# A change to a kernel

A Trainium2 kernel in Tile. Each change is traced through the code before it is run; then its result is given, and at the end why.

## The inputs

From the reference program:

~~~python
kernel_name = 'mk_decoder_preln_d2_seqx_r4_ab9c46'
~~~

The reference program's inputs, by name, type and shape:

~~~text
x: float32 [2, 1024, 256]
ctx_1024: float32 [2, 64, 256]
mask_SxS2_ik0: int32 [1024, 64]
L0_attn_W_in: float32 [512, 256]
L0_attn_W_dt: float32 [16, 256]
L0_attn_b_dt: float32 [16]
L0_attn_W_B: float32 [1024, 256]
L0_attn_W_C: float32 [1024, 256]
L0_attn_W_out: float32 [256, 256]
L0_attn_A_log: float32 [16]
L0_xattn_Wq: float32 [256, 256]
L0_xattn_bq: float32 [256]
L0_xattn_Wk: float32 [256, 256]
L0_xattn_bk: float32 [256]
L0_xattn_Wv: float32 [256, 256]
L0_xattn_bv: float32 [256]
L0_xattn_Wo: float32 [256, 256]
L0_xattn_bo: float32 [256]
L0_ffn_kernel: bfloat16 [256, 256]
L0_ffn_input_scale: float32 [1]
L0_ffn_kernel_scale: float32 [1]
L0_ffn_bias: bfloat16 [256]
L1_attn_Wq: float32 [256, 1024]
L1_attn_Wkv: float32 [256, 2048]
L1_attn_Wout: float32 [1024, 256]
L1_attn_b_out: float32 [256]
L1_attn_pos_emb: float32 [64, 64]
L1_xattn_w_q: float32 [256, 1024]
L1_xattn_w_k: float32 [256, 1024]
L1_xattn_w_v: float32 [256, 1024]
L1_xattn_out_w: float32 [256, 1024]
L1_xattn_out_b: float32 [256]
L1_ffn_w1: float32 [8, 256, 704]
L1_ffn_w3: float32 [8, 256, 704]
L1_ffn_w2: float32 [8, 704, 256]
~~~

## The kernel

This version passes the check below. Parts that the changes do not touch are left out, as marked.

~~~python
from contextlib import ExitStack
import concourse.bass as bass
import concourse.tile as tile
from concourse import mybir
from concourse.bass import ds
from concourse._compat import with_exitstack
F32 = mybir.dt.float32
BF16 = mybir.dt.bfloat16
I32 = mybir.dt.int32
AF = mybir.ActivationFunctionType
ALU = mybir.AluOpType
AX = mybir.AxisListType
PSUM = bass.MemoryType.PSUM
P = 128
B, S, D = 2, 1024, 256
NT = S // P
TT = B * NT
H = 16
# ... lines 19 to 32 stand in the diff
def rep(ap, n):
    p, a = ap.shape
    return ap.unsqueeze(1).to_broadcast([p, n, a])
@with_exitstack
def tile_decoder(ctx: ExitStack, tc: tile.TileContext, g: dict, out: bass.AP):
    nc = tc.nc
    V, A, G, PE = nc.vector, nc.scalar, nc.gpsimd, nc.tensor
    cpool = ctx.enter_context(tc.tile_pool(name="const", bufs=1))
    spool = ctx.enter_context(tc.tile_pool(name="small", bufs=2))
    def load(pool, name, shape, src, dtype=F32, eng=None):
        t = pool.tile(shape, dtype, tag=name, name=name)
        (eng or nc.sync).dma_start(t[:], src)
        return t
    def kxn(ap):
        return ap.rearrange("(c p) n -> p c n", p=P)
    cst = load(cpool, "cst", [P, C_ALL], g["const"])
    ident = cst[:, C_ID : C_ID + P]
    rev = cst[:, C_REV : C_REV + P]
# ... lines 51 to 57 stand in the diff
        load(cpool, f"x{i}", [P, D], g["x"][i // NT, (i % NT) * P : (i % NT + 1) * P, :])
        for i in range(TT)
    ]
    turn = [0]
    def evac(out_ap, in_ap):
        turn[0] ^= 1
        if turn[0]:
            A.copy(out_ap, in_ap)
        else:
            V.tensor_copy(out_ap, in_ap)
    def mm(out_ap, lhsT, rhs, start=True, stop=True):
        PE.matmul(out_ap, lhsT, rhs, start=start, stop=stop)
    def ln_stats(tiles):
        n = len(tiles)
        mv = spool.tile([P, TT, 2], F32, tag="ln_mv", name="ln_mv")
        for i, x in enumerate(tiles):
            st = spool.tile([P, 6], F32, tag="ln_st", name="ln_st")
            V.bn_stats(st[:], x[:])
            V.bn_aggr(mv[:, i, :], st[:])
        v = spool.tile([P, TT], F32, tag="ln_v", name="ln_v")
        r = spool.tile([P, TT], F32, tag="ln_r", name="ln_r")
        u = spool.tile([P, TT], F32, tag="ln_u", name="ln_u")
        v, r, u = v[:, :n], r[:, :n], u[:, :n]
        V.tensor_scalar(v, mv[:, :n, 1], EPS, None, ALU.add)
        A.activation(u, v, AF.Sqrt)
        V.reciprocal(r, u)
        V.tensor_tensor(u, r, r, ALU.mult)
        V.tensor_tensor(u, u, v, ALU.mult)
        V.tensor_scalar(u, u, -0.5, 1.5, ALU.mult, ALU.add)
        V.tensor_tensor(r, r, u, ALU.mult)
        return mv, r
    def ln_apply(out_ap, x, mv, r, i):
        V.tensor_scalar(out_ap, x[:], mv[:, i, 0:1], r[:, i : i + 1], ALU.subtract, ALU.mult)
    def ln_transposed(tiles, xT, pspool, ps_tag, xTrev=None):
        n = len(tiles)
        mv, r = ln_stats(tiles)
        for i, x in enumerate(tiles):
            xn = spool.tile([P, D], F32, tag="ln_xn", name="ln_xn")
            ln_apply(xn[:], x, mv, r, i)
            ps = pspool.tile([P, 2, P], F32, tag=ps_tag, name="ln_ps")
            for c in range(2):
                PE.transpose(ps[:, c, :], xn[:, c * P : (c + 1) * P], ident)
            evac(xT[:, :, i * P : (i + 1) * P], ps[:])
            if xTrev is not None:
                ps = pspool.tile([P, 2, P], F32, tag=ps_tag, name="ln_ps")
                for c in range(2):
                    mm(ps[:, c, :], xn[:, c * P : (c + 1) * P], rev)
                evac(xTrev[:, :, (n - 1 - i) * P : (n - i) * P], ps[:])
    ahead = {}
    def load_ahead(wp, cp):
        def get(name, *args, pool=wp, **kw):
            ahead[name] = load(pool, name, *args, **kw)
        for w, q in (("q", nc.sync), ("k", nc.scalar), ("v", nc.sync), ("o", nc.scalar)):
            get(f"w{w}", [P, 2, D], kxn(g[f"x0_W{w}"]), eng=q)
        get("bq", [P, 2], g["x0_bq"])
        get("bk", [P, 2], g["x0_bk"])
        get("bv", [P, D], g["x0_bv"].to_broadcast([P, D]))
        get("bo", [P, D], g["x0_bo"].to_broadcast([P, D]))
        get("kern", [P, 2, D], kxn(g["f0_kernel"]), dtype=BF16)
        get("fbias", [P, D], g["f0_bias"].to_broadcast([P, D]), dtype=BF16)
        sc = ahead["fsc"] = wp.tile([P, 2], F32, tag="fsc", name="fsc")
        nc.sync.dma_start(sc[:, 0:1], g["f0_sin"].to_broadcast([P, 1]))
        nc.sync.dma_start(sc[:, 1:2], g["f0_sk"].to_broadcast([P, 1]))
        get("c_wq", [P, 2, 1024], kxn(g["c_Wq"]), pool=cp)
        get("c_wkv", [P, 2, 2048], kxn(g["c_Wkv"]), eng=nc.scalar, pool=cp)
        get("c_wo", [P, 8, D], kxn(g["c_Wout"]), pool=cp)
        get("c_bo", [P, D], g["c_bout"].to_broadcast([P, D]), pool=cp)
        pos = ahead["pos"] = cp.tile([P, TMAX], F32, tag="pos", name="pos")
        nc.sync.dma_start(pos[0:64, :], g["c_pos"])
        nc.sync.dma_start(pos[64:128, :], g["c_pos"])
    def load_expert(wp, e):
        wg = load(wp, "wg", [P, 2, FF], kxn(g["e_w1"][e]))
        wu = load(wp, "wu", [P, 2, FF], kxn(g["e_w3"][e]), eng=nc.scalar)
        wd = wp.tile([P, NF, D], F32, tag="wd", name="wd")
# ... lines 132 to 135 left out
    def mamba(prefetch):
        with ExitStack() as es:
            wp = es.enter_context(tc.tile_pool(name="m_w", bufs=1))
            w1 = es.enter_context(tc.tile_pool(name="m_1", bufs=1))
            w2 = es.enter_context(tc.tile_pool(name="m_2", bufs=2))
            psb = es.enter_context(tc.tile_pool(name="m_psb", bufs=1, space=PSUM))
            pss = es.enter_context(tc.tile_pool(name="m_pss", bufs=4, space=PSUM))
            psy = es.enter_context(tc.tile_pool(name="m_psy", bufs=1, space=PSUM))
            wdt = load(wp, "wdt", [P, 2, H], kxn(g["W_dtT"]))
            wB = load(wp, "wB", [P, 2, H * HD], kxn(g["W_BT"]))
            wC = load(wp, "wC", [P, 2, H * HD], kxn(g["W_CT"]), eng=nc.scalar)
            win = load(wp, "win", [P, 2, 2 * D], kxn(g["W_inT"]))
            wout = load(wp, "wout", [P, 2, D], kxn(g["W_outT"]), eng=nc.scalar)
            bdt = load(wp, "bdt", [P, H], g["b_dt"].to_broadcast([P, H]))
            alog = load(wp, "alog", [P, H], g["A_log"].to_broadcast([P, H]))
            aexp = wp.tile([P, H], F32, tag="aexp", name="aexp")
            A.activation(aexp[:], alog[:], AF.Exp)
            for b in range(B):
                tiles = xs[b * NT : (b + 1) * NT]
                xT = w1.tile([P, 2, S], F32, tag="xT", name="m_xT", bufs=2)
                ln_transposed(tiles, xT, pss, "ps")
                dt = w2.tile([P, NT, H], F32, tag="dt", name="dt")
                Ad = w2.tile([P, NT, H], F32, tag="Ad", name="Ad")
                dps = pss.tile([P, NT, H], F32, tag="ps", name="dps")
                for j in range(NT):
                    for c in range(2):
                        mm(dps[:, j, :], xT[:, c, j * P : (j + 1) * P], wdt[:, c, :], c == 0, c == 1)
                raw = w2.tile([P, NT, H], F32, tag="raw", name="raw")
                V.tensor_tensor(raw[:], dps[:], rep(bdt[:], NT), ALU.add)
                e = w2.tile([P, NT, H], F32, tag="sp_e", name="sp_e")
                V.scalar_tensor_tensor(e[:], raw[:], -1.0, raw[:], ALU.mult, ALU.max)
                A.activation(e[:], e[:], AF.Exp, scale=-1.0)
                u = w2.tile([P, NT, H], F32, tag="sp_u", name="sp_u")
                V.tensor_scalar(u[:], e[:], 2.0, None, ALU.add)
                V.reciprocal(u[:], u[:])
                V.tensor_tensor(u[:], u[:], e[:], ALU.mult)
                z = w2.tile([P, NT, H], F32, tag="sp_z", name="sp_z")
                V.tensor_tensor(z[:], u[:], u[:], ALU.mult)
                V.tensor_scalar(e[:], z[:], 1.0 / 17, None, ALU.mult)
                for k in (15, 13, 11, 9, 7, 5, 3):
                    V.scalar_tensor_tensor(e[:], e[:], 1.0 / k, z[:], ALU.add, ALU.mult)
                V.scalar_tensor_tensor(e[:], e[:], 1.0, u[:], ALU.add, ALU.mult)
                V.tensor_scalar(e[:], e[:], 2.0, None, ALU.mult)
                V.scalar_tensor_tensor(dt[:], raw[:], 0.0, e[:], ALU.max, ALU.add)
                V.scalar_tensor_tensor(Ad[:], dt[:], -1.0, rep(aexp[:], NT), ALU.mult, ALU.mult)
                st = w2.tile([P, 8, 32], F32, tag="st", name="st")
# ... lines 182 to 189 left out
                            ps = pss.tile([P, 512], F32, tag="ps", name="bc_ps")
# ... lines 191 to 197 left out
    def mamba_chunk(ti, j, jj, xT, BT, CT, dt, Ad, st, wB, win, wout, w2, psb, pss, psy):
# ... lines 199 to 201 left out
        xz = pss.tile([P, 512], F32, tag="ps", name="xz")
        for c in range(2):
            mm(xz[:], xT[:, c, tok], win[:, c, :], c == 0, c == 1)
        X = w2.tile([P, H, 16], F32, tag="X", name="X")
# ... lines 206 to 209 left out
        bps = psb.tile([P, 1024], F32, tag="big", name="bps")
# ... lines 211 to 215 left out
        cps = pss.tile([P, 3, H], F32, tag="ps", name="cps")
# ... lines 217 to 227 left out
        yps = psy.tile([P, 2, D], F32, tag="y", name="yps")
        for p in range(8):
            mm(yps[:, 1, p * 32 : (p + 1) * 32], CT[:, p, loc], st[:, p, :])
        for q in range(4):
            heads = range(8 * (q // 2) + q % 2, 8 * (q // 2) + 8, 2)
            r0 = 64 * (q % 2)
            TA = w2.tile([P, 4, P], F32, tag="TA", name="TA")
            G.tensor_tensor(TA[:], rep(gt, 4), bc(a[:, heads.start : heads.stop : 2], P), ALU.mult)
            lps = pss.tile([P, 4, P], F32, tag="ps", name="lps")
            gps = pss.tile([P, 4, P], F32, tag="ps", name="gps")
# ... lines 238 to 260 left out
        tps = pss.tile([P, 2, P], F32, tag="ps", name="tps")
        for c in range(2):
            PE.transpose(tps[:, c, :], yf[:, c * P : (c + 1) * P], ident)
        yT = w2.tile([P, 2, P], F32, tag="yT", name="yT")
        evac(yT[:], tps[:])
        ops = pss.tile([P, D], F32, tag="ps", name="ops")
# ... lines 267 to 273 left out
        ps = pspool.tile([P, 2, P], F32, tag=tag, name="ctx_ps")
# ... lines 275 to 281 left out
    def softmax64(ssb, scale, pool):
        mx = pool.tile([P, H], F32, tag="mx", name="mx")
# ... lines 284 to 286 left out
        sm = pool.tile([P, H], F32, tag="sm", name="sm")
# ... lines 288 to 290 left out
    def attn_transposed(ssb, pool, pspool, tag):
        sf = ssb[:].rearrange("p h k -> p (h k)")
        aT = pool.tile([P, 8, P], F32, tag="aT", name="aT")
        for q in range(2):
            ps = pspool.tile([P, 4, P], F32, tag=tag, name="aT_ps")
            for i in range(4):
                p = 4 * q + i
                PE.transpose(ps[:, i, :], sf[:, p * P : (p + 1) * P], ident)
            evac(aT[:, 4 * q : 4 * q + 4, :], ps[:])
        return aT
    def xattn0():
        with ExitStack() as es:
            wp = es.enter_context(tc.tile_pool(name="a_w", bufs=1))
            w2 = es.enter_context(tc.tile_pool(name="a_2", bufs=2))
            psb = es.enter_context(tc.tile_pool(name="a_psb", bufs=2, space=PSUM))
            pss = es.enter_context(tc.tile_pool(name="a_pss", bufs=4, space=PSUM))
            wq, wk, wv, wo, bq, bk, bv, bo = (ahead[n] for n in ("wq", "wk", "wv", "wo", "bq", "bk", "bv", "bo"))
            cT, cT2 = ctx_transposed(wp, pss, "ps")
            kT = wp.tile([P, 2, P], F32, tag="kT", name="kT")
            for f in range(2):
                ps = pss.tile([P, P], F32, tag="ps", name="k_ps")
                for c in range(2):
                    mm(ps[:], wk[:, c, f * P : (f + 1) * P], cT[:, c, :], c == 0, c == 1)
                A.activation(kT[:, f, :], ps[:], AF.Identity, bias=bk[:, f : f + 1])
            for b in range(B):
                Kbd = w2.tile([P, 2, 8, S2], F32, tag="Kbd", name="Kbd")
                for f in range(2):
                    V.tensor_tensor(Kbd[:, f], rep(kT[:, f, b * S2 : (b + 1) * S2], 8), bc(h8, S2), ALU.mult)
                ps = pss.tile([P, D], F32, tag="ps", name="v_ps")
                for c in range(2):
                    mm(ps[:], cT2[:, c, b].rearrange("p i k -> p (i k)"), wv[:, c, :], c == 0, c == 1)
                v2 = w2.tile([P, D], F32, tag="v2", name="v2")
                V.tensor_tensor(v2[:], ps[:], bv[:], ALU.add)
# ... lines 324 to 327 left out
                xT = w2.tile([P, 2, S], F32, tag="xT", name="a_xT")
                ln_transposed(xs[b * NT : (b + 1) * NT], xT, pss, "ps")
                for half in range(2):
                    qT = w2.tile([P, 2, 512], F32, tag="qT", name="qT")
                    for f in range(2):
                        ps = pss.tile([P, 512], F32, tag="ps", name="q_ps")
                        for c in range(2):
                            mm(ps[:], wq[:, c, f * P : (f + 1) * P], xT[:, c, half * 512 : (half + 1) * 512], c == 0, c == 1)
                        A.activation(qT[:, f, :], ps[:], AF.Identity, bias=bq[:, f : f + 1])
                    for jj in range(4):
                        x = xs[b * NT + half * 4 + jj]
                        sps = psb.tile([P, H, S2], F32, tag="big", name="sps")
                        for f in range(2):
                            mm(sps[:, 8 * f : 8 * f + 8, :], qT[:, f, jj * P : (jj + 1) * P], Kbd[:, f])
                        ssb = w2.tile([P, H, S2], F32, tag="ssb", name="ssb")
                        evac(ssb[:], sps[:])
                        softmax64(ssb, 0.25, w2)
                        aT = attn_transposed(ssb, w2, pss, "ps")
                        yps = pss.tile([P, 2, P], F32, tag="ps", name="ay_ps")
                        for p in range(8):
                            r0 = 32 * (p % 4)
                            mm(yps[r0 : r0 + 32, p // 4, :], Vbd[:, p].rearrange("p i d -> p (i d)"), aT[:, p, :])
                        yT = w2.tile([P, 2, P], F32, tag="yT", name="ayT")
                        evac(yT[:], yps[:])
                        ops = pss.tile([P, D], F32, tag="ps", name="ao_ps")
                        for c in range(2):
                            mm(ops[:], yT[:, c, :], wo[:, c, :], c == 0, c == 1)
                        o = w2.tile([P, D], F32, tag="o", name="ao")
                        V.tensor_tensor(o[:], ops[:], bo[:], ALU.add)
                        V.tensor_tensor(x[:], x[:], o[:], ALU.add)
    def ffn0():
        with ExitStack() as es:
            wp = es.enter_context(tc.tile_pool(name="f_w", bufs=1))
            w2 = es.enter_context(tc.tile_pool(name="f_2", bufs=2))
            pss = es.enter_context(tc.tile_pool(name="f_pss", bufs=2, space=PSUM))
            kern, bias, sc = (ahead[n] for n in ("kern", "fbias", "fsc"))
            idb = wp.tile([P, P], BF16, tag="idb", name="idb")
            V.tensor_copy(idb[:], ident)
            prod = wp.tile([P, 1], F32, tag="prod", name="prod")
            V.tensor_tensor(prod[:], sc[:, 0:1], sc[:, 1:2], ALU.mult)
            def scalar(name):
                return wp.tile([P, 2], F32, tag=name, name=name)
            r0, rh, sh, sl, er, rl = (scalar(f"rc{i}") for i in range(6))
            V.reciprocal(r0[:], sc[:])
            for dst, src in ((rh, r0), (sh, sc)):
                V.tensor_scalar(dst[:].bitcast(I32), src[:].bitcast(I32), -4096, None, ALU.bitwise_and)
            V.tensor_tensor(sl[:], sc[:], sh[:], ALU.subtract)
            V.tensor_tensor(er[:], sh[:], rh[:], ALU.mult)
            V.tensor_scalar(er[:], er[:], -1.0, 1.0, ALU.mult, ALU.add)
            V.tensor_tensor(sl[:], sl[:], rh[:], ALU.mult)
            V.tensor_tensor(er[:], er[:], sl[:], ALU.subtract)
            V.tensor_tensor(rl[:], er[:], r0[:], ALU.mult)
            def quantize(dst, src, which, n):
                q = w2.tile([P, 1024], F32, tag="qz_q", name="qz_q")[:, :n]
                e = w2.tile([P, 1024], F32, tag="qz_e", name="qz_e")[:, :n]
                w = slice(which, which + 1)
                V.tensor_scalar(e, src, rl[:, w], None, ALU.mult)
                V.scalar_tensor_tensor(q, src, rh[:, w], e, ALU.mult, ALU.add)
                V.tensor_scalar(e.bitcast(I32), q.bitcast(I32), 0x7F800000, None, ALU.bitwise_and)
                V.tensor_scalar(e, e, 2.0**-6, 1.5 * 2.0**20, ALU.max, ALU.mult)
                V.tensor_tensor(q, q, e, ALU.add)
                V.tensor_tensor(q, q, e, ALU.subtract)
                V.scalar_tensor_tensor(e, q, -1.0, q, ALU.mult, ALU.max)
                V.tensor_scalar(e, e, 448.0, 3.0e38, ALU.is_gt, ALU.mult)
                V.tensor_scalar(e, e, 3.0e38, None, ALU.mult)
                V.tensor_tensor(q, q, e, ALU.add)
                V.tensor_tensor(dst, q, e, ALU.subtract)
            kq = wp.tile([P, 2, D], BF16, tag="kq", name="kq")
            quantize(kq[:].rearrange("p c n -> p (c n)"), kern[:].rearrange("p c n -> p (c n)"), 1, 512)
            mv, r = ln_stats(xs)
            for q4 in range(TT // 4):
                xb = w2.tile([P, 4, D], BF16, tag="xb", name="xb")
                for i in range(4):
                    ln_apply(xb[:, i, :], xs[4 * q4 + i], mv, r, 4 * q4 + i)
                xq = w2.tile([P, 4, D], BF16, tag="xq", name="xq")
                quantize(xq[:].rearrange("p c n -> p (c n)"), xb[:].rearrange("p c n -> p (c n)"), 0, 1024)
                for i in range(4):
                    x = xs[4 * q4 + i]
                    tps = pss.tile([P, 2, P], BF16, tag="t", name="f_tps")
                    for c in range(2):
                        PE.transpose(tps[:, c, :], xq[:, i, c * P : (c + 1) * P], idb[:])
                    xqT = w2.tile([P, 2, P], BF16, tag="xqT", name="xqT")
                    evac(xqT[:], tps[:])
                    ops = pss.tile([P, D], F32, tag="o", name="f_ops")
                    for c in range(2):
                        mm(ops[:], xqT[:, c, :], kq[:, c, :], c == 0, c == 1)
                    yb = w2.tile([P, D], BF16, tag="yb", name="yb")
                    V.tensor_scalar(yb[:], ops[:], prod[:], None, ALU.mult)
# ... lines 416 to 571 stand in the diff
            w1 = es.enter_context(tc.tile_pool(name="d_1", bufs=1))
            w2 = es.enter_context(tc.tile_pool(name="d_2", bufs=2))
            psb = es.enter_context(tc.tile_pool(name="d_psb", bufs=2, space=PSUM))
            pss = es.enter_context(tc.tile_pool(name="d_pss", bufs=4, space=PSUM))
            wq = load(wp, "d_wq", [P, 2, 1024], kxn(g["x1_wq"]))
            wk = load(wp, "d_wk", [P, 2, 1024], kxn(g["x1_wk"]), eng=nc.scalar)
            wv = load(wp, "d_wv", [P, 2, 1024], kxn(g["x1_wv"]))
            wo = load(wp, "d_wo", [P, 8, D], kxn(g["x1_owT"]), eng=nc.scalar)
            bo = load(wp, "d_bo", [P, D], g["x1_ob"].to_broadcast([P, D]))
            mi = load(wp, "d_mi", [P, NT, S2], g["mask"].rearrange("(j p) k -> p j k", p=P), dtype=I32)
            mb = wp.tile([P, NT, S2], F32, tag="d_mb", name="d_mb")
            V.tensor_scalar(mb[:], mi[:], 0.0, -1.0e9, ALU.is_equal, ALU.mult)
            cT, cT2 = ctx_transposed(wp, pss, "ps")
            kT = wp.tile([P, 8, P], F32, tag="d_kT", name="d_kT")
            for p in range(8):
                ps = pss.tile([P, P], F32, tag="ps", name="dk_ps")
                for c in range(2):
                    mm(ps[:], wk[:, c, p * P : (p + 1) * P], cT[:, c, :], c == 0, c == 1)
                evac(kT[:, p, :], ps[:])
            for b in range(B):
                Kbd = w2.tile([P, 8, 2, S2], F32, tag="d_Kbd", name="d_Kbd")
                Vbd = w2.tile([P, 8, 2, HD], F32, tag="d_Vbd", name="d_Vbd")
                vps = psb.tile([P, 1024], F32, tag="big", name="dv_ps")
                for n in range(2):
                    for c in range(2):
                        mm(vps[:, n * 512 : (n + 1) * 512], cT2[:, c, b].rearrange("p i k -> p (i k)"),
                           wv[:, c, n * 512 : (n + 1) * 512], c == 0, c == 1)
                v4 = vps[:].rearrange("p (q i d) -> p q i d", i=2, d=HD)
                for i in range(2):
                    V.tensor_scalar(Kbd[:, :, i, :], kT[:, :, b * S2 : (b + 1) * S2], h2[:, i : i + 1], None, ALU.mult)
                    V.tensor_scalar(Vbd[:, :, i, :], v4[:, :, i, :], h2[:, i : i + 1], None, ALU.mult)
                if b == B - 1:
                    prefetch()
                xT = w2.tile([P, 2, S], F32, tag="xT", name="d_xT")
                ln_transposed(xs[b * NT : (b + 1) * NT], xT, pss, "ps")
                for half in range(2):
                    qT = w1.tile([P, 8, 512], F32, tag="d_qT", name="d_qT", bufs=2)
                    for p in range(8):
                        ps = pss.tile([P, 512], F32, tag="ps", name="dq_ps")
                        for c in range(2):
                            mm(ps[:], wq[:, c, p * P : (p + 1) * P], xT[:, c, half * 512 : (half + 1) * 512], c == 0, c == 1)
                        evac(qT[:, p, :], ps[:])
                    for jj in range(4):
                        j = half * 4 + jj
                        x = xs[b * NT + j]
                        sps = psb.tile([P, H, S2], F32, tag="big", name="d_sps")
                        for p in range(8):
                            mm(sps[:, 2 * p : 2 * p + 2, :], qT[:, p, jj * P : (jj + 1) * P], Kbd[:, p])
                        ssb = w2.tile([P, H, S2], F32, tag="ssb", name="d_ssb")
                        V.scalar_tensor_tensor(ssb[:], sps[:], 0.125, rep(mb[:, j, :], H), ALU.mult, ALU.add)
                        softmax64(ssb, 1.0, w2)
                        aT = attn_transposed(ssb, w2, pss, "ps")
                        yT = w2.tile([P, 8, P], F32, tag="yT", name="d_yT")
                        for q in range(2):
                            yps = pss.tile([P, 4, P], F32, tag="ps", name="dy_ps")
                            for i in range(4):
                                p = 4 * q + i
                                mm(yps[:, i, :], Vbd[:, p].rearrange("p i d -> p (i d)"), aT[:, p, :])
                            evac(yT[:, 4 * q : 4 * q + 4, :], yps[:])
                        ops = pss.tile([P, D], F32, tag="ps", name="do_ps")
                        for p in range(8):
                            mm(ops[:], yT[:, p, :], wo[:, p, :], p == 0, p == 7)
                        o = w2.tile([P, D], F32, tag="o", name="d_o")
                        V.tensor_tensor(o[:], ops[:], bo[:], ALU.add)
                        V.tensor_tensor(x[:], x[:], o[:], ALU.add)
    def moe(ep, loaded):
        with ExitStack() as es:
            w1 = es.enter_context(tc.tile_pool(name="e_1", bufs=1))
            w2 = es.enter_context(tc.tile_pool(name="e_2", bufs=2))
            pss = es.enter_context(tc.tile_pool(name="e_pss", bufs=4, space=PSUM))
            pso = es.enter_context(tc.tile_pool(name="e_pso", bufs=2, space=PSUM))
            order = [xs[b * NT + e] for e in range(NE) for b in range(B)]
            xT = w1.tile([P, 2, B * S], F32, tag="e_xT", name="e_xT")
            ln_transposed(order, xT, pss, "ps")
            for e in range(NE):
                wg, wu, wd = loaded.pop(0)
                if e + len(loaded) + 1 < NE:
                    loaded.append(load_expert(ep, e + len(loaded) + 1))
                hT = w2.tile([P, NF, B * P], F32, tag="hT", name="hT")
                xe = xT[:, :, e * B * P : (e + 1) * B * P]
                for f in range(NF):
                    fs = min(P, FF - f * P)
                    ps = pss.tile([P, 2, B * P], F32, tag="ps", name="e_ps")
                    for i, w in enumerate((wg, wu)):
                        for c in range(2):
                            mm(ps[0:fs, i, :], w[:, c, f * P : f * P + fs], xe[:, c, :], c == 0, c == 1)
                    sg = w2.tile([P, B * P], F32, tag="sg", name="sg")
                    A.activation(sg[0:fs, :], ps[0:fs, 0, :], AF.Sigmoid)
                    V.tensor_tensor(sg[0:fs, :], sg[0:fs, :], ps[0:fs, 0, :], ALU.mult)
                    V.tensor_tensor(hT[0:fs, f, :], sg[0:fs, :], ps[0:fs, 1, :], ALU.mult)
                for b in range(B):
                    x = xs[b * NT + e]
                    ops = pso.tile([P, D], F32, tag="o", name="e_ops")
                    for f in range(NF):
                        fs = min(P, FF - f * P)
                        mm(ops[:], hT[0:fs, f, b * P : (b + 1) * P], wd[0:fs, f, :], f == 0, f == NF - 1)
                    o = w2.tile([P, D], F32, tag="e_o", name="e_o")
                    V.tensor_tensor(o[:], x[:], ops[:], ALU.add)
                    nc.sync.dma_start(out[b, e * P : (e + 1) * P, :], o[:])
    with tc.tile_pool(name="ahead_c", bufs=1) as cp:
        with tc.tile_pool(name="ahead", bufs=1) as wp:
            mamba(lambda: load_ahead(wp, cp))
            xattn0()
            ffn0()
        cope()
    with tc.tile_pool(name="e_w", bufs=3) as ep:
        loaded = []
        xattn1(lambda: loaded.extend(load_expert(ep, e) for e in range(2)))
        moe(ep, loaded)
def constants():
    import numpy as np
    i = np.arange(P)
    c = np.zeros((P, C_ALL), np.float32)
    c[:, C_ID : C_ID + P] = i[:, None] == i[None, :]
    c[:, C_REV : C_REV + P] = i[:, None] == P - 1 - i[None, :]
# ... lines 687 to 693 stand in the diff
def kernel(**inputs):
    import numpy as np
    import concourse.bacc as bacc
    from concourse.bass_utils import run_bass_kernel_spmd as run
    a = {k: np.asarray(v) for k, v in inputs.items()}
    T = np.transpose
    laid = {
        "const": constants(),
        "x": a["x"],
        "ctx": a["ctx_1024"],
        "mask": a["mask_SxS2_ik0"],
        "W_inT": T(a["L0_attn_W_in"]),
        "W_dtT": T(a["L0_attn_W_dt"]),
        "b_dt": a["L0_attn_b_dt"].reshape(1, -1),
        "W_BT": T(a["L0_attn_W_B"]),
        "W_CT": T(a["L0_attn_W_C"]),
        "W_outT": T(a["L0_attn_W_out"]),
        "A_log": a["L0_attn_A_log"].reshape(1, -1),
        "x0_Wq": a["L0_xattn_Wq"],
        "x0_bq": T(a["L0_xattn_bq"].reshape(2, P)),
        "x0_Wk": a["L0_xattn_Wk"],
        "x0_bk": T(a["L0_xattn_bk"].reshape(2, P)),
        "x0_Wv": a["L0_xattn_Wv"],
        "x0_bv": a["L0_xattn_bv"].reshape(1, -1),
        "x0_Wo": a["L0_xattn_Wo"],
        "x0_bo": a["L0_xattn_bo"].reshape(1, -1),
        "f0_kernel": a["L0_ffn_kernel"],
        "f0_sin": a["L0_ffn_input_scale"].reshape(1, 1),
# ... lines 722 to 731 left out
        "x1_owT": T(a["L1_xattn_out_w"]),
# ... lines 733 to 739 left out
    for name, v in laid.items():
        v = np.ascontiguousarray(v)
        arrays[f"in_{name}"] = v
        g[name] = nc.dram_tensor(f"in_{name}", v.shape, mybir.dt.from_np(v.dtype), kind="ExternalInput").ap()
    out = nc.dram_tensor("out_x", (B, S, D), F32, kind="ExternalOutput").ap()
# ... lines 745 to 748 left out
~~~

## The check

Each version is built for the chip and then run in the instruction-level simulator with its race detector on. The run must end, and the outputs must be finite and agree with the reference within bounds. A version can fail by a data race, a semaphore race, a deadlock, NaN or inf, wrong values, a read of memory that it has not written, or a refusal by the build. The simulator fills memory that was never written with NaN and refuses most reads of bytes that still belong to an earlier tile. Tile gives a tile its slot at its first write; tiles of one tag take their slots in the order in which the code first writes them, while other ready work may be reordered; a deadlock over slots is found when the kernel is built. The race detector takes semaphore waits and drains, with what follows from them, as order. Queue order serves between TensorE's matmuls and transposes, except in the row-tile case below; on another engine it does not order a compute instruction's write after an earlier compute instruction's read, whatever the distance. It also counts as data races, when nothing orders them, two engines on one PSUM bank and 32-partition quadrant, reads included; two matmuls from different row tiles of one tiling mode into one bank and quadrant; and two Pool instructions in which different Q7 cores both read or both write the same 16 partitions, the cores being counted from each operand's start partition. A wait on an engine's compute instruction covers its earlier compute instructions. Most reads of SBUF or PSUM bytes last written under another tensor's name are refused, padding included.

## Change 1, to the kernel above

~~~diff
--- before.py
+++ after.py
@@ -19,14 +19,18 @@
 S2 = 64
 HD = 64
 TMAX = 64
-CH = 160
+CF = 288
+CHK = 8
+NCH = CF // CHK
+NTAB = TMAX + CHK + 1
+MAGIC = 8388608.0
 FF = 704
 NE = 8
 NF = (FF + P - 1) // P
 EPS = 1e-5
 C_ID, C_REV, C_LE, C_GT, C_ONE = 0, 128, 256, 384, 512
-C_T1, C_H8, C_H2 = 640, 704, 712
-C_ALL = 714
+C_NEG, C_H8, C_H2 = 640, 656, 664
+C_ALL = 666
 def bc(ap, n):
     shape = list(ap.shape) + [n]
     return ap.unsqueeze(len(shape) - 1).to_broadcast(shape)
@@ -51,7 +55,7 @@
     le = cst[:, C_LE : C_LE + P]
     gt = cst[:, C_GT : C_GT + P]
     ones = cst[:, C_ONE : C_ONE + P]
-    t1c = cst[:, C_T1 : C_T1 + TMAX]
+    negc = cst[:, C_NEG : C_NEG + 16]
     h8 = cst[:, C_H8 : C_H8 + 8]
     h2 = cst[:, C_H2 : C_H2 + 2]
     xs = [
@@ -416,156 +420,207 @@
                     V.tensor_tensor(yb[:], yb[:], bias[:], ALU.add)
                     V.tensor_tensor(x[:], x[:], yb[:], ALU.add)
     def cope():
+        save = nc.dram_tensor("x_save", (TT, P, D), F32, kind="Internal").ap()
+        flags = cpool.tile([P, 64, 4], F32, tag="c_flags", name="c_flags")
+        fi = cpool.tile([1, 1], I32, tag="c_fi", name="c_fi")
+        for i, x in enumerate(xs):
+            nc.sync.dma_start(save[i], x[:])
+        cope_pass([(0, CF)], flags, fi)
+        n = nc.values_load(fi[0:1, 0:1], min_val=0, max_val=1)
+        with tc.If(n > 0):
+            for i, x in enumerate(xs):
+                nc.sync.dma_start(x[:], save[i])
+            cope_pass([(c, min(c + CF, S)) for c in range(0, S, CF)], None, None)
+    def cope_pass(blocks, flags, fi):
         with ExitStack() as es:
             wp = es.enter_context(tc.tile_pool(name="c_w", bufs=1))
             w1 = es.enter_context(tc.tile_pool(name="c_1", bufs=1))
             w2 = es.enter_context(tc.tile_pool(name="c_2", bufs=2))
             w3 = es.enter_context(tc.tile_pool(name="c_3", bufs=3))
-            psb = es.enter_context(tc.tile_pool(name="c_psb", bufs=2, space=PSUM))
-            psc = es.enter_context(tc.tile_pool(name="c_psc", bufs=1, space=PSUM))
-            pss = es.enter_context(tc.tile_pool(name="c_pss", bufs=2, space=PSUM))
+            psc = es.enter_context(tc.tile_pool(name="c_psc", bufs=2, space=PSUM))
+            pss = es.enter_context(tc.tile_pool(name="c_pss", bufs=4, space=PSUM))
             wq, wkv, wo, bo, pos = (ahead[n] for n in ("c_wq", "c_wkv", "c_wo", "c_bo", "pos"))
+            cols_in = blocks[-1][1]
             pd = wp.tile([P, TMAX], F32, tag="pd", name="pd")
-            V.tensor_tensor(pd[:, 0 : TMAX - 1], pos[:, 1:TMAX], pos[:, 0 : TMAX - 1], ALU.subtract)
+            V.tensor_tensor(pd[:, 0 : TMAX - 1], pos[:, 0 : TMAX - 1],
+                            pos[:, TMAX - 1 : TMAX].to_broadcast([P, TMAX - 1]), ALU.subtract)
             V.tensor_copy(pd[:, TMAX - 1 : TMAX], pos[:, TMAX - 1 : TMAX])
-            pm = wp.tile([P, CH], F32, tag="pm", name="pm")
-            G.memset(pm[:], 0.0)
-            V.tensor_tensor(pm[:, 0 : TMAX - 2], pos[:, TMAX - 1 : TMAX].to_broadcast([P, TMAX - 2]),
-                            pos[:, 1 : TMAX - 1], ALU.subtract)
-            def scores(b, h, half, qT, kT):
-                r0 = 64 * (h % 2)
-                rows = slice(r0, r0 + 64)
-                Pt = w2.tile([P, 4, S], F32, tag="P", name="P")
+            def scores(gi, half, rows, qT, kT):
+                Pt = w2.tile([P, 4, cols_in], F32, tag="P", name="P")
                 St = w2.tile([P, 4, S], F32, tag="S", name="S")
                 eps = pss.tile([P, 4, TMAX], F32, tag="ps", name="eps")
                 for u in range(4):
                     c0 = half * 512 + u * P
                     mm(eps[:, u, :], qT[rows, c0 : c0 + P], pd[rows, :])
-                dE = w2.tile([P, 4, TMAX], F32, tag="dE", name="dE")
-                V.tensor_copy(dE[:], eps[:])
+                E = w2.tile([P, 4, NTAB], F32, tag="E", name="E")
+                E63 = w2.tile([P, 4], F32, tag="E63", name="E63")
+                A.copy(E[:, :, 0 : TMAX - 1], eps[:, :, 0 : TMAX - 1])
+                A.copy(E63[:], eps[:, :, TMAX - 1])
+                G.memset(E[:, :, TMAX - 1 : NTAB], 0.0)
                 for u in range(4):
                     c0 = half * 512 + u * P
-                    ps = psb.tile([P, S], F32, tag="big", name="sim_ps")
                     for n in range(2):
-                        mm(ps[:, n * 512 : (n + 1) * 512], qT[rows, c0 : c0 + P], kT[rows, n * 512 : (n + 1) * 512])
-                    A.activation(Pt[:, u, :], ps[:], AF.Sigmoid, scale=0.125)
-                    V.tensor_scalar(St[:, u, :], ps[:], 0.125, dE[:, u, TMAX - 1 : TMAX], ALU.mult, ALU.add)
+                        ps = pss.tile([P, 512], F32, tag="ps", name="sim_ps")
+                        mm(ps[:], qT[rows, c0 : c0 + P], kT[rows, n * 512 : (n + 1) * 512])
+                        w = min(cols_in - n * 512, 512)
+                        if w > 0:
+                            A.activation(Pt[:, u, n * 512 : n * 512 + w], ps[:, 0:w], AF.Sigmoid, scale=0.125)
+                        A.activation(St[:, u, n * 512 : (n + 1) * 512], ps[:], AF.Identity,
+                                     bias=E63[:, u : u + 1], scale=0.125)
                 for u in range(4):
                     V.tensor_tensor_scan(Pt[:, u, :], Pt[:, u, :], Pt[:, u, :], 0.0, ALU.add, ALU.bypass)
-                fl = w2.tile([P, 4], F32, tag="fl", name="fl")
-                V.tensor_scalar(fl[:], Pt[:, :, CH], float(TMAX - 1), None, ALU.is_lt)
-                fps = pss.tile([1, 4], F32, tag="ps", name="fps")
-                mm(fps[:], ones[:, 0:1], fl[:])
-                fs = w2.tile([1, 1], F32, tag="fs", name="fs")
-                V.tensor_reduce(fs[:], fps[:], AX.X, ALU.add)
-                fi = w2.tile([1, 1], I32, tag="fi", name="fi")
-                V.tensor_scalar(fi[:], fs[:], 0.5, float(TMAX - 1), ALU.is_gt, ALU.mult)
-                return dict(b=b, h=h, half=half, qT=qT, P=Pt, S=St, dE=dE, fi=fi)
-            def encode(k):
-                rows = slice(64 * (k["h"] % 2), 64 * (k["h"] % 2) + 64)
+                if flags is not None:
+                    V.tensor_scalar(flags[:, gi, :], Pt[:, :, cols_in - 1], float(TMAX - 1), None, ALU.is_lt)
+                return dict(half=half, rows=rows, P=Pt, S=St, E=E)
+            def encode(k, u0, c0, c1):
+                nch = (c1 - c0) // CHK
+                Pb = k["P"][:, u0 : u0 + 2, c0:c1].rearrange("p u (c r) -> p u c r", r=CHK)
+                st = w2.tile([P, 2, nch], F32, tag="st", name="st")
+                lo = 1 if c0 == 0 else 0
+                if lo:
+                    G.memset(st[:, :, 0:1], 0.5)
+                V.tensor_scalar(st[:, :, lo:nch], k["P"][:, u0 : u0 + 2, c0 + lo * CHK - 1 : c1 - 1 : CHK],
+                                0.5, TMAX - 0.75, ALU.max, ALU.min)
+                V.tensor_scalar(st[:], st[:], -0.5, MAGIC, ALU.add, ALU.add)
+                k0 = w2.tile([P, 2, nch], F32, tag="k0", name="k0")
+                V.tensor_scalar(k0[:], st[:], -MAGIC, None, ALU.add)
+                mk = w2.tile([P, 6, 2, nch], I32, tag="mk", name="mk")
+                for i in range(6):
+                    V.tensor_scalar(mk[:, i, :, 0:nch], st[:].bitcast(I32), 32 >> i, None, ALU.bitwise_and)
+                b = w2.tile([P, 2, nch, CHK], F32, tag="b", name="b")
+                G.tensor_tensor(b[:], Pb, bc(k0[:], CHK), ALU.subtract)
+                T = w2.tile([P, 2, nch, 41], F32, tag="T", name="T")
+                E = k["E"][:, u0 : u0 + 2, :]
+                def table(a, n):
+                    return E[:, :, a : a + n].unsqueeze(2).to_broadcast([P, 2, nch, n])
+                G.tensor_copy(T[:], table(0, 41))
+                for i in range(6):
+                    sh = 32 >> i
+                    n = CHK + 2 + sh - 1
+                    f = -(-sh // CHK) if c0 == 0 else 0
+                    src = table(32, n)[:, :, f:nch, :] if i == 0 else T[:, :, f:nch, sh : sh + n]
+                    V.copy_predicated(T[:, :, f:nch, 0:n], bc(mk[:, i, :, f:nch], n), src)
+                s = w2.tile([P, 2, nch, CHK + 1], F32, tag="s", name="s")
+                V.tensor_tensor(s[:], T[:, :, 0:nch, 1 : CHK + 2], T[:, :, 0:nch, 0 : CHK + 1], ALU.subtract)
                 cps = psc.tile([P, 2, 512], F32, tag="corr", name="corr")
-                cv = [cps[:, n, 0 : 2 * CH].rearrange("p (u r) -> p u r", u=2) for n in range(2)]
-                for t in range(TMAX - 1):
-                    w = CH - t
-                    r = w3.tile([P, 4, CH], F32, tag="r", name="r")
-                    c = w2.tile([P, 4, CH], F32, tag="c", name="c")
-                    A.activation(r[:, :, 0:w], k["P"][:, :, t:CH], AF.Relu, bias=t1c[:, t : t + 1], scale=-1.0)
-                    V.scalar_tensor_tensor(c[:, :, 0:w], r[:, :, 0:w], 1.0, bc(k["dE"][:, :, t], w), ALU.min, ALU.mult)
-                    for n in range(2):
-                        mm(cv[n][:, :, t:CH], ident, c[:, 2 * n : 2 * n + 2, 0:w], t == 0, False)
-                for u in range(4):
-                    c0 = k["half"] * 512 + u * P
-                    mm(cv[u // 2][:, u % 2, :], k["qT"][rows, c0 : c0 + P], pm[rows, :], False, u % 2 == 1)
-                for n in range(2):
-                    s = k["S"][:, 2 * n : 2 * n + 2, 0:CH]
-                    V.tensor_tensor(s, s, cv[n], ALU.subtract)
-            def encode_rest(k):
-                n = nc.values_load(k["fi"][0:1, 0:1], min_val=0, max_val=TMAX - 1)
-                with tc.For_i(0, n, 3) as t0:
-                    tb = w1.tile([P, 3], F32, tag="tb", name="tb")
-                    V.tensor_copy(tb[:], t1c[:, ds(t0, 3)])
-                    de = w1.tile([P, 4, 3], F32, tag="de", name="de")
-                    V.tensor_copy(de[:], k["dE"][:, :, ds(t0, 3)])
-                    for i in range(3):
-                        for u in range(4):
-                            r = w1.tile([P, S - CH], F32, tag="rr", name="rr")
-                            A.activation(r[:], k["P"][:, u, CH:S], AF.Relu, bias=tb[:, i : i + 1], scale=-1.0)
-                            V.tensor_scalar(r[:], r[:], 1.0, de[:, u, i : i + 1], ALU.min, ALU.mult)
-                            s = k["S"][:, u, CH:S]
-                            V.tensor_tensor(s, s, r[:], ALU.subtract)
+                cv = [cps[:, u, 0 : c1 - c0].rearrange("p (c r) -> p c r", r=CHK) for u in range(2)]
+                for u in range(2):
+                    mm(cv[u], ident, T[:, u, 0:nch, 0:1].to_broadcast([P, nch, CHK]), True, False)
+                for m in range(CHK + 1):
+                    f = max(m - 1, 0)
+                    w = CHK - f
+                    r = w3.tile([P, 2, nch, CHK], F32, tag="r", name="r")
+                    c = w3.tile([P, 2, nch, CHK], F32, tag="c", name="c")
+                    A.activation(r[:, :, 0:nch, 0:w], b[:, :, 0:nch, f:CHK], AF.Relu, bias=negc[:, m : m + 1])
+                    V.scalar_tensor_tensor(c[:, :, 0:nch, 0:w], r[:, :, 0:nch, 0:w], 1.0,
+                                           bc(s[:, :, 0:nch, m], w), ALU.min, ALU.mult)
+                    for u in range(2):
+                        mm(cv[u][:, :, f:CHK], ident, c[:, u, 0:nch, 0:w], False, m == CHK)
+                sv = k["S"][:, u0 : u0 + 2, c0:c1]
+                V.tensor_tensor(sv, sv, cps[:, :, 0 : c1 - c0], ALU.add)
             def attend(k, v, yT):
-                h, half = k["h"], k["half"]
-                r0 = 64 * (h % 2)
+                half, rows = k["half"], k["rows"]
                 mx = w2.tile([P, 4], F32, tag="cmx", name="cmx")
                 sm = w2.tile([P, 4], F32, tag="csm", name="csm")
                 V.tensor_reduce(mx[:], k["S"][:], AX.X, ALU.max, negate=True)
-                dg = w2.tile([P, 4, P], F32, tag="dg", name="dg")
                 for u in range(4):
-                    A.activation(k["S"][:, u, :], k["S"][:, u, :], AF.Exp, bias=mx[:, u : u + 1], accum_out=sm[:, u : u + 1])
+                    su = k["S"][:, u, :]
+                    A.activation(su, su, AF.Exp, bias=mx[:, u : u + 1], accum_out=sm[:, u : u + 1])
                 V.reciprocal(sm[:], sm[:])
                 for u in range(4):
-                    V.tensor_scalar(dg[:, u, :], ident, sm[:, u : u + 1], None, ALU.mult)
-                aT = w1.tile([P, NT, 512], F32, tag="caT", name="caT")
+                    su = k["S"][:, u, :]
+                    G.tensor_scalar(su, su, sm[:, u : u + 1], 1.0, ALU.mult, ALU.mult)
+                yps = pss.tile([P, 512], F32, tag="ps", name="cy_ps")
                 for j in range(NT):
                     ps = pss.tile([P, 4, P], F32, tag="ps", name="caT_ps")
                     for u in range(4):
-                        mm(ps[:, u, :], k["S"][:, u, j * P : (j + 1) * P], dg[:, u, :])
-                    evac(aT[:, j, :], ps[:].rearrange("p u i -> p (u i)"))
-                yps = pss.tile([P, 512], F32, tag="ps", name="cy_ps")
-                for j in range(NT):
-                    mm(yps[r0 : r0 + 64, :], v[:, j, r0 : r0 + 64], aT[:, j, :], j == 0, j == NT - 1)
-                evac(yT[r0 : r0 + 64, half * 512 : (half + 1) * 512], yps[r0 : r0 + 64, :])
-            def project_out(b, pair, yT):
+                        PE.transpose(ps[:, u, :], k["S"][:, u, j * P : (j + 1) * P], ident)
+                    aT = w3.tile([P, 512], F32, tag="caT", name="caT")
+                    A.copy(aT[:], ps[:].rearrange("p u i -> p (u i)"))
+                    mm(yps[rows, :], v[:, j, rows], aT[:], j == 0, j == NT - 1)
+                evac(yT[rows, half * 512 : (half + 1) * 512], yps[rows, :])
+            def project_out(b, wo_p, yT):
                 for j in range(NT):
                     x = xs[b * NT + j]
                     ps = pss.tile([P, D], F32, tag="ps", name="co_ps")
-                    mm(ps[:], yT[:, j * P : (j + 1) * P], wo[:, pair, :])
+                    mm(ps[:], yT[:, j * P : (j + 1) * P], wo_p)
                     V.tensor_tensor(x[:], x[:], ps[:], ALU.add)
-            def project_in(pair, xT, xR):
-                cols = slice(pair * P, (pair + 1) * P)
+            def project_in(wq_p, wk_p, wv_p, xT, xR):
                 qT = w2.tile([P, S], F32, tag="cqT", name="cqT")
                 kT = w2.tile([P, S], F32, tag="ckT", name="ckT")
                 v = w2.tile([P, NT, P], F32, tag="cv", name="cv")
-                for dst, w, c0, src in ((qT, wq, 0, xT), (kT, wkv, 0, xR)):
+                for dst, w, src in ((qT, wq_p, xT), (kT, wk_p, xR)):
                     for n in range(2):
                         ps = pss.tile([P, 512], F32, tag="ps", name="cp_ps")
                         for c in range(2):
-                            mm(ps[:], w[:, c, cols], src[:, c, n * 512 : (n + 1) * 512], c == 0, c == 1)
+                            mm(ps[:], w(c), src[:, c, n * 512 : (n + 1) * 512], c == 0, c == 1)
                         evac(dst[:, n * 512 : (n + 1) * 512], ps[:])
                 for n in range(2):
                     ps = pss.tile([P, 4, P], F32, tag="ps", name="cv_ps")
                     for i in range(4):
                         j = 4 * n + i
                         for c in range(2):
-                            mm(ps[:, i, :], xR[:, c, j * P : (j + 1) * P], wkv[:, c, 1024 + pair * P : 1024 + (pair + 1) * P], c == 0, c == 1)
+                            mm(ps[:, i, :], xR[:, c, j * P : (j + 1) * P], wv_p(c), c == 0, c == 1)
                     evac(v[:, 4 * n : 4 * n + 4, :], ps[:])
                 return qT, kT, v
-            def groups():
-                for b in range(B):
-                    xT = w1.tile([P, 2, S], F32, tag="cxT", name="cxT")
-                    xR = w1.tile([P, 2, S], F32, tag="cxR", name="cxR")
-                    tiles = xs[b * NT : (b + 1) * NT]
-                    ln_transposed(tiles, xT, pss, "ps", xR)
-                    for x in tiles:
-                        V.tensor_tensor(x[:], x[:], bo[:], ALU.add)
-                    for pair in range(8):
-                        qT, kT, v = project_in(pair, xT, xR)
-                        yT = w2.tile([P, S], F32, tag="cyT", name="cyT")
-                        for i in range(4):
-                            k = scores(b, 2 * pair + i // 2, i % 2, qT, kT)
-                            yield k, v, yT, pair, i == 3
-            def finish(k, v, yT, pair, last):
-                encode(k)
-                encode_rest(k)
+            def one_pair(b, pair, xT, xR):
+                def cut(name, w, first):
+                    if isinstance(pair, int):
+                        return lambda c: w[:, c, pair * P + first : (pair + 1) * P + first]
+                    t = w1.tile([P, 2, P], F32, tag=name, name=name)
+                    V.tensor_copy(t[:], w[:, :, ds(pair * P + first, P)])
+                    return lambda c: t[:, c, :]
+                if isinstance(pair, int):
+                    wo_p = wo[:, pair, :]
+                else:
+                    wo_p = wo[:].rearrange("p q n -> p (q n)")[:, ds(pair * D, D)]
+                qT, kT, v = project_in(cut("pq", wq, 0), cut("pk", wkv, 0), cut("pv", wkv, 1024), xT, xR)
+                yT = w2.tile([P, S], F32, tag="cyT", name="cyT")
+                for i in range(4):
+                    r0 = 64 * (i // 2)
+                    gi = 32 * b + 4 * pair + i if isinstance(pair, int) else None
+                    k = scores(gi, i % 2, slice(r0, r0 + 64), qT, kT)
+                    yield k, v, yT, wo_p, b, i == 3
+            def finish(k, v, yT, wo_p, b, last):
+                for c0, c1 in blocks:
+                    for u0 in (0, 2):
+                        encode(k, u0, c0, c1)
                 attend(k, v, yT)
                 if last:
-                    project_out(k["b"], pair, yT)
-            before = None
-            for this in groups():
-                if before is not None:
-                    finish(*before)
-                before = this
-            finish(*before)
+                    project_out(b, wo_p, yT)
+            def ahead_by_one(groups):
+                before = None
+                for this in groups:
+                    if before is not None:
+                        finish(*before)
+                    before = this
+                finish(*before)
+            def batch(b):
+                xT = w1.tile([P, 2, S], F32, tag="cxT", name="cxT")
+                xR = w1.tile([P, 2, S], F32, tag="cxR", name="cxR")
+                tiles = xs[b * NT : (b + 1) * NT]
+                ln_transposed(tiles, xT, pss, "ps", xR)
+                for x in tiles:
+                    V.tensor_tensor(x[:], x[:], bo[:], ALU.add)
+                return xT, xR
+            if flags is not None:
+                def all_groups():
+                    for b in range(B):
+                        xT, xR = batch(b)
+                        for pair in range(8):
+                            yield from one_pair(b, pair, xT, xR)
+                ahead_by_one(all_groups())
+                fl = w2.tile([P, 1], F32, tag="fl", name="fl")
+                V.tensor_reduce(fl[:], flags[:].rearrange("p g u -> p (g u)"), AX.X, ALU.add)
+                fps = pss.tile([1, 1], F32, tag="ps", name="fps")
+                mm(fps[:], ones[:, 0:1], fl[:])
+                V.tensor_scalar(fi[:], fps[:], 0.5, None, ALU.is_gt)
+            else:
+                for b in range(B):
+                    xT, xR = batch(b)
+                    with tc.For_i(0, 8, 1) as pair:
+                        for group in one_pair(b, pair, xT, xR):
+                            finish(*group)
     def xattn1(prefetch):
         with ExitStack() as es:
             wp = es.enter_context(tc.tile_pool(name="d_w", bufs=1))
@@ -687,7 +742,7 @@
     c[:, C_LE : C_LE + P] = i[:, None] <= i[None, :]
     c[:, C_GT : C_GT + P] = i[:, None] > i[None, :]
     c[:, C_ONE : C_ONE + P] = 1.0
-    c[:, C_T1 : C_T1 + TMAX] = np.arange(1, TMAX + 1)
+    c[:, C_NEG : C_NEG + 16] = -np.arange(16)
     c[:, C_H8 : C_H8 + 8] = i[:, None] // 16 == np.arange(8)
     c[:, C_H2 : C_H2 + 2] = i[:, None] // 64 == np.arange(2)
     return c
~~~

### Trace

1. The hunks, in the diff's order.
   - Constants: `CH=160` goes; `CF=288`, `CHK=8`, `NTAB=73`, `MAGIC` come. Columns `C_NEG` (16) replace `C_T1` (64), so `C_ALL` is 666.
   - `negc` replaces `t1c`.
   - `cope` gains DRAM `x_save`, `cpool` tiles `c_flags` [P,64,4] and `c_fi`, a first pass over `[(0, CF)]`, and under `tc.If(n > 0)` a second pass over four blocks.
   - `cope_pass`: PSUM becomes `psc` bufs=2 and `pss` bufs=4, and `psb` goes. `pd` is redefined. Tags `E`, `E63`, `st`, `k0`, `mk`, `b`, `T`, `s` are new in `c_2`; `c` and `caT` move to `c_3`; `pq`, `pk`, `pv` are new in `c_1`; `dE`, `dg`, `rr`, `tb`, `de`, `pm` go.
   - `constants()` fills `C_NEG`.

2. Constants. `C_NEG=640`, 16 wide, ends at 656 = `C_H8`; 8 more gives 664 = `C_H2`; 2 more gives 666. `negc[:, m]` with m up to 8 lies inside 16 columns, and `-np.arange(16)` fills it. This agrees throughout.

3. PSUM. `corr` is [P,2,512] F32 = 4 KiB = 2 banks, times 2 bufs = 4. `ps` holds at most one bank, times 4 = 4. The total is 8 banks of 8. `attend` holds `cy_ps` while `caT_ps` rotates: the fourth `caT_ps` needs the slot of an earlier one, which its `A.copy` into `aT` frees. No cycle over slots arises.

4. Does the table indexing stay in bounds? For i=0, sh=32, n=8+2+31=41; `table(32, 41)` ends at 73 = `NTAB`. For i=1, sh=16, n=25, the source ends at 41 = width of `T`. For i=5, sh=1, n=10, it ends at 11. Then `s` reads `T` 0..9, exactly the last n. For c0=0, chunks below `f` are left at their unshifted values; a chunk c has k0 at most 8c, so bit sh needs c ≥ ceil(sh/8) = `f`. In bounds and consistent.

5. Are `st` and `E` fully written? In block (0,288), nch=36 and lo=1; the source slice 7:287:8 holds 35 elements for `st[:, :, 1:36]`, and `G.memset(st[:, :, 0:1], 0.5)` fills element 0. In block (288,576), 287:575:8 gives 36. The last block, (864,1024), has nch = 160/8 = 20 and 863:1023:8 gives 20. `E` columns 0..62 come from `A.copy`, and 63..72 from the memset. Nothing is left unwritten.

6. Flags: gi = 32b+4·pair+i runs from 0 to 63, so every slice of `flags` is written in the first pass before `V.tensor_reduce(fl[:], flags...)`. `fi` is written by VectorE as I32 before `values_load`.

7. GpSimd operands: `b`, `T`, `k0`, `E`, `S`, `Pt`, `st` and `sm` are all SBUF tiles. `E` is filled from PSUM by ScalarE, not by Pool. The rule that Pool cannot reach PSUM is kept.

8. SBUF space. The second pass has `cols_in = blocks[-1][1]` = `min(864 + 288, 1024)` = 1024, so `Pt` returns to [P,4,1024], while the new tables stay alongside it. Bytes per partition, second pass:
   - `P` 16384×2 = 32768; `S` 32768.
   - `cqT`, `ckT`, `cv`, `cyT`: 4096×2 each = 32768.
   - `cxT` + `cxR`: 8192 each = 16384. Subtotal 114688.
   - `T`: 2·36·41·4 = 11808, ×2 = 23616. Subtotal 138304.
   - `st`, `k0`: 288×2 each = 1152. `mk`: 1728×2 = 3456. `b`: 2304×2 = 4608. `s`: 2592×2 = 5184. Subtotal 152704.
   - `r`, `c`: 2304×3 each = 13824. `caT`: 2048×3 = 6144. Subtotal 172672.
   - `E`: 1168×2 = 2336. `E63`, `cmx`, `csm`: 32×2 each = 192. `pd` 256.
   - `pq`, `pk`, `pv`: 1024 each = 3072. Subtotal 178528.

9. Pools live at the same time. `const`: `cst` 2664, `xs` 16×1024 = 16384, `c_flags` 1024, `c_fi` 32, total 20104. `small`: `ln_xn` 2048, `ln_mv` 256, `ln_v`/`ln_r`/`ln_u` 384, `ln_st` 64, total 2752. `ahead_c`: `c_wq` 8192, `c_wkv` 16384, `c_wo` 8192, `c_bo` 1024, `pos` 256, total 34048. `ahead` is closed, since `cope()` is called outside its `with`. The sum is 178528+20104+2752+34048 = 235432 bytes.

10. The limit. The Trainium skill's SBUF page gives 224 KiB active and about 208 KiB usable once the 16 KiB descriptor scratch is taken, which is 212992 bytes. The need is 235432, over by 22440. It also exceeds the full 224 KiB (229376).

11. Is the accounting sound? The old `cope` by the same method: `P`, `S` and the four `c*T`/`cv` tags 98304; `cxT`, `cxR` 16384; `caT` 16384; `dE` 2048; `c` 5120; `r` 7680; `rr` 3456; `dg` 4096; `pd`+`pm` 896; small ones about 420. That is about 154800, plus 19240+2752+34048, giving about 210800. It fits just under about 208 KiB, as a passing version must.

12. Does the first pass fit? There `cols_in` = 288, so `P` is 4608×2 = 9216 (23552 less), and `cut` returns slices of the weights, so `pq`/`pk`/`pv` (3072) do not exist: 235432−26624 = 208808, under the limit by 4184. So only the second pass overflows.

13. Could the second pass escape because its condition is false at run time? `tc.If(n > 0)` is a runtime branch; its body is traced and allocated when the kernel is built. Nor can the two passes share more than they do: the first pass's pools close with its `ExitStack`, and the sum in step 8 counts the second pass alone. Every tag in it is written in each pair iteration, in pools whose printed `bufs` are 1, 2 or 3.

14. Remaining places. In-place `copy_predicated` within `T` reads ahead of where it writes (`sh : sh + n` into `0:n`); the Trainium skill does not say in what order that instruction handles the overlap. `save` is stored before the first pass changes `x`, and Tile orders those accesses. Neither matters once the build fails.

15. Weighing. The space overflow in the fallback pass is certain on every schedule and is met while the kernel is being built, before any simulated read, race or value. The in-place predicated copy is only a possible fault and would come later. The forecast is a refusal for lack of SBUF space.

Verdict before the run: the build refuses it (chance of passing: 5 in 100).

### Result

The version was refused by the build.

~~~text
ValueError: Not enough space for pool "c_2" with 135.625 kb per partition, max_allocated=0 in MemoryType.SB. There was 133 kb per partition left
  Pool allocated at kernel.py:438
  line 801, in kernel: tile_decoder(tc, g, out)
~~~

## Trying a fix

Steps 8 to 13 found it: the fallback's `c_2` needs 135.625 kb against 133 left. `c_3`, still to come, adds 19.5, so 22 must go. Every chunk-sized table scales with block width, 1440 bytes per chunk; narrowing only the fallback's blocks keeps the first pass untouched.

~~~diff
--- before.py
+++ after.py
@@ -431,5 +431,5 @@
             for i, x in enumerate(xs):
                 nc.sync.dma_start(x[:], save[i])
-            cope_pass([(c, min(c + CF, S)) for c in range(0, S, CF)], None, None)
+            cope_pass([(c, c + P) for c in range(0, S, P)], None, None)
     def cope_pass(blocks, flags, fi):
         with ExitStack() as es:
~~~

With 128 columns `nch` is 16 instead of 36. `c_2` falls to 115 kb and `c_3` to 12, together 127 of the 133 left. Eight blocks cover `S` exactly, and only the first has `c0 == 0`, whose largest `f` is 4. The fallback traces more instructions. Faults hidden behind the allocation, such as the dynamic slices under `tc.If` or the DRAM save, remain the main risk. Chance of passing: 73 in 100.

The patched version was refused by the build.

~~~text
ValueError: Not enough space for pool "d_2" with 58.25 kb per partition, max_allocated=0 in MemoryType.SB. There was 57.5 kb per partition left
  Pool allocated at kernel.py:628
  line 801, in kernel: tile_decoder(tc, g, out)
~~~

### A second try, on top of the first

The first fault is gone: the message now names `d_2` of `xattn1`, which needs 58.25 kb where 57.5 kb is left, 768 bytes short. `xattn1` has no changed line, so what lives around it grew. `c_flags` takes 64·4·4 = 1024 bytes and `c_fi` a padded 32. Both come from `cpool`, which stays open to the end, though only `cope` uses them. Against these 1056 bytes, `cst` lost only 48 columns, 192 bytes, a net growth of 864, more than the shortage. The two `cpool.tile` lines set it off. The repair tried here is to end their lifetime before `xattn1`. `cp`, the pool `ahead_c`, is open across the `cope()` call and closes right after, so both tiles still outlive the first pass and the read into `n`.

~~~diff
--- before.py
+++ after.py
@@ -422,6 +422,6 @@
     def cope():
         save = nc.dram_tensor("x_save", (TT, P, D), F32, kind="Internal").ap()
-        flags = cpool.tile([P, 64, 4], F32, tag="c_flags", name="c_flags")
-        fi = cpool.tile([1, 1], I32, tag="c_fi", name="c_fi")
+        flags = cp.tile([P, 64, 4], F32, tag="c_flags", name="c_flags")
+        fi = cp.tile([1, 1], I32, tag="c_fi", name="c_fi")
         for i, x in enumerate(xs):
             nc.sync.dma_start(save[i], x[:])
~~~

The move frees 1056 bytes for `xattn1` against 768 missing, leaving 288 spare. While `ahead_c` is open, `const` shrinks by what `ahead_c` gains, so totals there stay equal; `moe` gains 1056 bytes too. `cp` is bound when `cope()` runs. The space faults should be closed. Races or values that the refusals hid, in the DRAM save or the in-place predicated copy, remain possible. Chance of passing: 78 in 100.

The patched version passed the check.

The run confirms that both space shortages are gone; on a chip the patched version was not run. The patch cures both faults. It gives up the fallback's 288-column blocks, tracing eight of 128 instead of four; the flag tiles lose nothing. A pool opened inside `cope` for `c_flags` and `c_fi` would also mend the second. The result does not show whether the fallback's body was executed, so its values are not proven.

## Why change 1 failed

Two rules of capacity decide the case. The pools open at one time must fit together in SBUF, of which the Trainium skill's SBUF page gives about 208 KiB usable per partition on trn2. A body under `tc.If` is allocated when the kernel is built, whatever its condition turns out to be. Before the change `P` and `S` had the same full width, but stood without `T` and its companions.

The second rule is lifetime: a tile's space belongs to its pool until that pool closes, long after the last use. The earlier kernel took `fl` and `fi` from `w2`, which closed with `cope`'s `ExitStack`, so `xattn1` never paid for them. The change put their successors into `cpool`, beside `cst` and `xs`, which stay to the end. That second shortage was in the changed version from the start, hidden by the first.

On a chip. The build refuses this version, so no program exists and nothing reaches a chip.

The trace in hindsight. The forecast was right as to the refusal. Step 8, with steps 9 and 10, decided it by adding up the second pass, and step 13 rightly had that pass allocated at build.

The trace stopped at `cope`. Step 9's 20104 against step 11's 19240 for `const` already shows 864 bytes of growth that last until the end, but no step adds up `xattn1` with them. Step 12's "So only the second pass overflows" holds for the two passes of `cope`, not for the kernel.

Several steps miss padding. Step 8, "`E`: 1168×2 = 2336": padded to 1184, it is 2368. Step 9, "`cst` 2664": padded, 2688; step 11's 19240 is 19264 for the same reason, so the growth stays 864. So "235432" is 235488, and step 10's "over by 22440" is 22496 against 212992. By the message, 133 kb less `c_2` and `c_3` is 22.125 kb short, or 22656 bytes: 160 more, which no step counts. The first try's "22 must go" is that figure rounded down. Step 12, "208808, under the limit by 4184", also omits `fl`: 208928, under 212992 by 4064, or by 3904 with those 160 bytes.

Step 13's "Every tag in it is written in each pair iteration" is false for three tags: `cxT` and `cxR` are written once per batch, and `pd` once per pass. They hold their space through the pair loop all the same, so the sum stands.

The in-place `copy_predicated` of step 14 is unchanged in the patched version, so the check accepts it there.

To carry over. When a runtime fallback calls the same routine with wider shapes, add up its pools for that call too, padded to 32 bytes and times bufs, since the branch is allocated at build whether or not it ever runs. Then add up the later stages with whatever the change put into a pool that outlives it.
